# A change to a kernel

A Trainium2 kernel in raw Bass. Each change is traced through the code before it is run; then its result is given, and at the end why.

## The inputs

From the reference program:

~~~python
kernel_name = 'mk_flamingo_gated_d4_seqx_r8_6b1b33'
~~~

The reference program's inputs, by name, type and shape:

~~~text
x: float32 [4, 256, 256]
ctx_2048: float32 [4, 512, 256]
mask_BxS2_ik0: int32 [4, 512]
mask_BxS2_bk0: bool [4, 512]
g_xattn: float32 [4]
g_ffn: float32 [4]
L0_xattn_Wq: float32 [256, 256]
L0_xattn_bq: float32 [256]
L0_xattn_Wk: float32 [256, 256]
L0_xattn_bk: float32 [256]
L0_xattn_Wv: float32 [256, 256]
L0_xattn_bv: float32 [256]
L0_xattn_Wo: float32 [256, 256]
L0_xattn_bo: float32 [256]
L0_xattn_ln_gamma: float32 [256]
L0_xattn_ln_beta: float32 [256]
L0_xattn_residual_scale: float32 []
L0_ffn_gate_w: float32 [8, 256]
L0_ffn_w_gate: float32 [8, 256, 176]
L0_ffn_w_up: float32 [8, 256, 176]
L0_ffn_w_down: float32 [8, 176, 256]
L0_ffn_shgate_w: float32 [256]
L0_ffn_shw_gate: float32 [256, 352]
L0_ffn_shw_up: float32 [256, 352]
L0_ffn_shw_down: float32 [352, 256]
L1_ffn_router_w: float32 [256, 8]
L1_ffn_shared_gate: float32 [256, 256]
L1_ffn_shared_up: float32 [256, 256]
L1_ffn_shared_down: float32 [256, 256]
L1_ffn_w_gate: float32 [8, 256, 128]
L1_ffn_w_up: float32 [8, 256, 128]
L1_ffn_w_down: float32 [8, 128, 256]
L2_xattn_wq: float32 [256, 256]
L2_xattn_bq: float32 [256]
L2_xattn_wkv: float32 [512, 256]
L2_xattn_bkv: float32 [512]
L2_xattn_wp: float32 [256, 256]
L2_xattn_bp: float32 [256]
L2_ffn_up_weight: float32 [1024, 256]
L2_ffn_down_weight: float32 [256, 1024]
L2_ffn_up_scale: float32 [1024]
L2_ffn_down_scale: float32 [256]
L2_ffn_output_scale: float32 [1]
L3_xattn_context_lens: int32 [1]
L3_xattn_Wq: float32 [256, 256]
L3_xattn_bq: float32 [256]
L3_xattn_gq: float32 [256]
L3_xattn_Wk: float32 [256, 256]
L3_xattn_bk: float32 [256]
L3_xattn_gk: float32 [256]
L3_xattn_Wv: float32 [256, 256]
L3_xattn_bv: float32 [256]
L3_xattn_Wk_img: float32 [256, 256]
L3_xattn_bk_img: float32 [256]
L3_xattn_gk_img: float32 [256]
L3_xattn_Wv_img: float32 [256, 256]
L3_xattn_bv_img: float32 [256]
L3_xattn_Wo: float32 [256, 256]
L3_xattn_bo: float32 [256]
L3_ffn_gate_w: float32 [16, 256]
L3_ffn_w1: float32 [16, 352, 256]
L3_ffn_w2: float32 [16, 256, 176]
L3_ffn_shared_w1: float32 [704, 256]
L3_ffn_shared_w2: float32 [256, 352]
~~~

## The kernel

This version passes the check below. Parts that the changes do not touch are left out, as marked.

~~~python
from contextlib import ExitStack
import numpy as np
import concourse.bass as bass
from concourse import mybir
F32 = mybir.dt.float32
F32R = mybir.dt.float32r
I32 = mybir.dt.int32
U8 = mybir.dt.uint8
ACT = mybir.ActivationFunctionType
ALU = mybir.AluOpType
AX = mybir.AxisListType
P = 128
D = 256
KC = D // P
B = 4
S = 256
M = 512
T = B * S // P
QT = S // P
KT = M // P
NH = 16
HD = D // NH
NP = NH // 2
G = NH // 4
VW = HD + 1
# ... lines 26 to 39 left out
BG, BU, BS, BD, BW = 0, D, 2 * D, 2 * D + P, 3 * D + P
SU, SD, SS, SW = 0, D, 2 * D, 2 * D + 1
WQ, WK, WV, WO, WKI, WVI = range(6)
# ... lines 43 to 45 left out
NB = len(BIAS) // 2
# ... lines 47 to 85 left out
        for st in stage[lead:]:
# ... lines 87 to 97 left out
    for st in order(peak):
        if st[0] in ("tk", "tq", "re"):
# ... lines 100 to 105 left out
        elif st[0] in ("xt", "ot", "wo"):
# ... lines 107 to 109 left out
PROJ_USE = {0: 0, 1: 1, 4: 2, 5: 2, 2: 3, 3: 4}
PROJ_BANKS = (5, 2, 3)
def flamingo(nc, a, out):
    first = -(-nc.sbuf_base // 64) * 64
    top = [0]
    def at(name, offset, shape, dt=F32):
# ... lines 116 to 128 left out
    ctx_hi = sb("ctx_hi", [P, KC, B * M], F32R)
    ctx_lo = sb("ctx_lo", [P, KC, B * M], F32R)
    KREG = region(32768)
# ... lines 132 to 138 left out
    QREG = region(32768)
    qst = [at(f"queries{i}", QREG + i * 16384, [P, 2, NP, S], F32R) for i in range(2)]
# ... lines 141 to 148 left out
    PREG = region(24576)
    probs = at("probs", PREG, [P, 3, 4, 2 * S])
    ff_raw = at("ff_raw", PREG, [P, 2, BW])
# ... lines 152 to 156 left out
    ct_raw = at("ct_raw", PREG, [P, B, KC, M])
    bias_raw = at("bias_raw", PREG + 16384, [P, NB, D])
# ... lines 159 to 180 left out
    bias = sb("bias", [P, NB, D], F32R)
# ... lines 182 to 188 left out
    consts = sb("consts", [P, 12])
# ... lines 190 to 193 left out
    ident = ident_r[:, :].bitcast(F32)
    ident_raw = at("ident_raw", KREG, [P, P])
    w2_diag = at("w2_diag", KREG + 4096, [P, 4, P])
    negmax = sb("negmax", [P, 2, QT, NH, 2])
    g_all = sb("g_all", [P, 8])
# ... lines 199 to 208 left out
    mask_i = sb("mask_i", [P, B * KT], I32)
    lens_i = sb("lens_i", [P, 1], I32)
    fscale = sb("fscale", [P, 2])
    scal = sb("scal", [P, 3])
    res_scale = scal[:, 0:1]
# ... lines 214 to 216 left out
    sems = {}
# ... lines 218 to 221 left out
    def attention_events(kind, blk):
        peak = blk != 0
        turn, exchange = rings(blk, peak)
        return {"xn_done": B, "b_full": len(exchange), "b_done": len(exchange), "b_hi": 0 if blk == 2 else 2 * B,
                "pj_full": 5 * B, "kq_hi": 6 * B, "kq_st": 6 * B, "v_done": KT * B,
                "t_full": len(turn), "t_act": len(turn),
                "st_full": UNITS_OF_BATCH * B, "p_exp": UNITS_OF_BATCH * B, "p_done": 0 if peak else PARTS * B,
                "mx_full": QT * NH * B if peak else 0, "mx_done": QT * NH * B if peak else 0,
                "neg_done": B if peak else 0, "o_full": PARTS * B, "o_done": G * B,
                "on_done": QT * B if peak else 0, "ss_done": 6 * B if blk == 3 else 0,
                "kn_done": {0: 0, 2: 2 * B, 3: 6 * B}[blk],
                "pw": {0: 2 * B, 2: B, 3: 7 * B}[blk]}[kind]
    counted = {}
    def before_attention(kind, blk):
        if (kind, blk) not in counted:
            counted[kind, blk] = sum(attention_events(kind, g) for g in (0, 2, 3) if g < blk)
        return counted[kind, blk]
    ATTENTION_EVENTS = (
        "xn_done b_full b_hi b_done pj_full kq_hi kq_st ss_done kn_done v_done t_full t_act "
        "st_full p_exp p_done mx_full mx_done o_full o_done neg_done on_done pw_in pw_out").split()
    FF_EVENTS = (
        "f_xn f_xt f_hi f_lo f_rt f_cb f_ct f_cth f_ctd f_pin f_pout f_gf f_sd f_uf f_td f_cf f_hm f_hh "
        "f_hr f_dd f_w1h f_w1r f_w2h f_w2r f_acc f_gh f_gl f_re f_ree").split()
    MEMORY_EVENTS = ("c_xn c_xt c_hi c_lo c_cnh c_cnl c_sf c_mx c_pn c_tf c_th c_tl c_pv c_x c_pin c_pout "
                     "c_mr q_int q_t q_tc q_diag q_sp").split()
    LOADS = ([f"d_x{b}" for b in range(B)] + [f"d_ct{b}" for b in range(B)] + [f"d_w0{m}" for m in range(4)] +
             [f"d_w3{m}" for m in range(6)] +
# ... lines 249 to 255 stand in the diff
    chain = {"dve": 0, "pool": 0}
    def wait(eng, kind, n):
        if isinstance(n, int) and n <= 0:
            return
        eng.wait_ge(sems[kind], n)
    def link(eng, name, ins):
        chain[name] += 1
        ins.then_inc(sems[name], 1)
        eng.wait_ge(sems[name], chain[name])
    def then(ins, kind):
        ins.then_inc(sems[kind], 1)
    def passes(eng, dst, lhs, rhs, start=True, stop=True, groups=KC):
# ... lines 268 to 275 left out
    def attention(blk):
# ... lines 277 to 279 left out
        hi_steps = [e for e in sorted(exchange, key=exchange.get)
                    if e[0] == "xt" or e[0] == "ot"]
        two = blk == 3
        def w(eng, kind, n):
            if n > 0:
                eng.wait_ge(sems[kind], n + before_attention("pw" if kind[:2] == "pw" else kind, blk))
# ... lines 286 to 289 left out
        def place(b, i):
            bank = PROJ_BANKS[(5 * b + PROJ_USE[i]) % 3]
            half = D if i == 5 else 0
            return psum[:, bank, half:half + D]
# ... lines 294 to 314 left out
        def add_bias(eng, dst, mat, m=P, stop=True):
# ... lines 316 to 329 left out
        def put_turned(eng, copy, u, src, kind):
            pairs, cols = slice(4 * u[3], 4 * u[3] + 4), slice(u[2] * P, (u[2] + 1) * P)
            src = src.rearrange("p (j c) -> p j c", c=P)
# ... lines 333 to 339 left out
        def pe(eng, early):
# ... lines 341 to 346 left out
            def kv(b, kt):
                if b == 0 and kt == 0:
                    if blk == 0:
                        eng.wait_ge(sems["w0_l"], 1)
                        eng.wait_ge(sems["bias_l"], 2)
                    elif blk == 2:
                        eng.wait_ge(sems["w2_l"], 2)
                    else:
                        eng.wait_ge(sems["w3_l"], 6)
                if blk == 0 and kt == 0:
                    eng.wait_ge(sems["ct_l" if b else "ct_l0"], max(b, 1))
# ... lines 358 to 367 left out
                bank = PROJ_BANKS[(5 * b + PROJ_USE[kt]) % 3]
                then(project(mats[WV], psum[:, bank, D:2 * D], lhs), "pj_full")
            def xt(st):
# ... lines 371 to 391 left out
            def turn_stacks(st):
# ... lines 393 to 398 left out
                for n, use in enumerate(uses(st)):
                    _, _, i, h = use
                    bank = 6 + n % 2
                    if n % 2:
                        w(eng, "b_done", exchange[use])
                    else:
                        w(eng, "t_act", turn[use])
                    src = (stk[:, :, :] if use[0] == "k" else stq[:, i]).rearrange(
                        "p (j two) c -> p j (two c)", two=2)
                    for j in range(4):
                        last = eng.matmul(psum[:, bank, j * P:(j + 1) * P], src[:, 4 * h + j, :], ident_r[:, :],
                                          start=True, stop=True, skip_group_check=True)
                    then(last, "b_full" if n % 2 else "t_full")
            def dt(b, qt):
                w(eng, "o_done", G * (b + 1))
                for part in range(2 if two else 1):
                    w(eng, "b_done", exchange[("dt", b, qt, part)])
                    for g in range(G):
                        last = eng.transpose(psum[:, 7, g * P:(g + 1) * P],
                                             o_t[:, g, part * S + qt * P:part * S + (qt + 1) * P], ident)
                    then(last, "b_full")
            def ot(st):
                w(eng, "b_done", exchange[st])
                if peak:
                    w(eng, "on_done", QT * (st[1] + 1))
                for c in range(KC):
                    for qt in range(QT):
                        last = eng.transpose(psum[:, 7, c * S + qt * P:c * S + (qt + 1) * P],
                                             o_n[:, qt, c * P:(c + 1) * P], ident)
                then(last, "b_full")
            def wo(st):
                if blk == 0 and st[1] == 0:
                    eng.wait_ge(sems["w0_l"], 4)
                w(eng, "b_done", exchange[st])
                for qt in range(QT):
                    lhs = xslice(ot_hi, ot_lo, qt)
                    dst = psum[:, 7, qt * S:(qt + 1) * S]
                    last = passes(eng, dst, lhs[:1] if blk == 2 else lhs, parts(WO),
                                  stop=blk == 2)
                    if blk != 2:
# ... lines 439 to 444 stand in the diff
                        w(eng, done, last + 1)
            def scores(c, u):
# ... lines 447 to 452 left out
                for i in range(2):
                    kt = 2 * (part % 2) + i
                    last = eng.matmul(psum[:, n % 2, i * S:(i + 1) * S],
                                      kst[c % 2][:, h // 2, kt * P:(kt + 1) * P],
                                      qst[c % 2][:, h % 2, h // 2, :], start=True, stop=True,
                                      skip_group_check=True)
                then(last, "st_full")
            def maxima(b, h):
# ... lines 461 to 464 left out
                for qt in range(QT):
                    n = QT * (NH * b + h) + qt
                    w(eng, "mx_done", n - 2)
                    last = eng.matmul(psum[:, PROJ_BANKS[n % 3], :],
                                      qst[b % 2][:, h % 2, h // 2, qt * P:(qt + 1) * P],
                                      kst[b % 2][:, h // 2, :], start=True, stop=True)
                    then(last, "mx_full")
            def weigh(c, part):
                g, half = divmod(part, 2)
                n = PARTS * c + part
                if half == 0:
# ... lines 476 to 480 left out
                if half == 0:
# ... lines 482 to 520 left out
        def act(eng):
# ... lines 522 to 532 left out
            def kv(b, kt):
# ... lines 534 to 536 left out
                bank = PROJ_BANKS[(5 * b + PROJ_USE[kt]) % 3]
                src = psum[:, bank, D:2 * D].rearrange("p (h c) -> p h c", c=HD)
# ... lines 539 to 546 left out
            def stack(b, i):
# ... lines 548 to 562 left out
                src = src_of(b, i).rearrange("p (h one c) -> p h one c", one=1, c=HD)
                then(eng.activation(dst, src.to_broadcast([P, NH, 2, HD]), ACT.Copy), "kq_hi")
            def exponentials(c, u):
                n = UNITS_OF_BATCH * c + u
                w(eng, "st_full", n + 1)
                if u % 4 == 0:
                    w(eng, "o_full", n // 4 - 2)
                then(eng.activation(probs[:, n // 4 % 3, u % 4, :], psum[:, n % 2, :], ACT.Exp, scale=SCALE),
                     "p_exp")
            def evacuate(c, g):
                w(eng, "o_full", PARTS * c + 2 * (g + 1))
# ... lines 574 to 577 left out
            for st in steps:
# ... lines 579 to 585 left out
                elif st[0] in ("tk", "tq", "re"):
                    for use in uses(st)[::2]:
                        w(eng, "t_full", turn[use] + 1)
                        put_turned(eng, lambda e, dst, src: e.activation(dst, src, ACT.Copy), use,
                                   psum[:, 6, :], "t_act")
                elif st in hi_steps and blk != 2:
                    w(eng, "b_full", exchange[st] + 1)
                    dst = xt_hi if st[0] == "xt" else ot_hi
# ... lines 594 to 599 left out
        def pool_root(eng, n, src, dst, width, times=None):
            w(eng, "pw_in", n + 1)
            ins = eng.tensor_tensor(dst, src, half_neg[:, 0:width], ALU.pow)
            if times is not None:
                link(eng, "pool", ins)
                ins = eng.tensor_tensor(dst, dst, times, ALU.mult)
            then(ins, "pw_out")
# ... lines 607 to 612 stand in the diff
                    pool_root(eng, n, ve[:, 0:QT], rstd[:, 0:QT], QT)
                    n += 1
                elif two and st[0] == "kv":
# ... lines 616 to 626 left out
        def dve(eng, early):
            roots = [0]
            root_of = {}
            def dl(ins):
                link(eng, "dve", ins)
# ... lines 632 to 635 left out
            def quantize(src, qt, slot):
                sc = small[:, slot:slot + 1]
                inv = small[:, slot + 1:slot + 2]
                dl(eng.tensor_reduce(sc, src, AX.X, ALU.max, apply_absolute_value=True))
                dl(eng.tensor_scalar(sc, sc, 1.0 / 127.0, 1e-8, ALU.mult, ALU.max))
                dl(eng.reciprocal(inv, sc))
                dl(eng.tensor_scalar(src, src, inv, MAGIC, ALU.mult, ALU.add))
                return eng.tensor_scalar(src, src, -MAGIC, 127.0, ALU.add, ALU.min)
            def ln(b):
                if blk == 0 and b:
                    eng.wait_ge(sems[f"d_x{b}"], 16)
                if b:
                    w(eng, "b_full", exchange[("xt", b - 1)] + 1)
# ... lines 649 to 744 left out
                    then(eng.tensor_tensor(dst, got[:, :, 0:HD], spread, ALU.mult), "b_done")
# ... lines 746 to 761 left out
            def wo(st):
# ... lines 763 to 773 left out
                for qt in range(QT):
                    src = psum[:, 7, qt * S:(qt + 1) * S]
# ... lines 776 to 783 left out
                if blk == 0:
# ... lines 785 to 793 left out
                    w(eng, "pw_out", root_of[("wo", b)] + 1)
                    for qt in range(QT):
                        ins = eng.tensor_scalar(o_n[:, qt, :], o_n[:, qt, :], mv[:, 2 + qt, 0:1],
                                                rstd[:, 2 + qt:3 + qt], ALU.subtract, ALU.mult)
# ... lines 798 to 815 left out
            def maxima(b, h):
                for qt in range(QT):
                    n = QT * (NH * b + h) + qt
                    w(eng, "mx_full", n + 1)
                    bank = psum[:, PROJ_BANKS[n % 3], :]
                    dst = negmax[:, b % 2, qt, h, :]
                    if two:
                        eng.tensor_reduce(dst[:, 0:1], bank[:, 0:IMG], AX.X, ALU.max, negate=True)
                        ins = eng.tensor_reduce(dst[:, 1:2], bank[:, IMG:M], AX.X, ALU.max, negate=True)
                    else:
                        ins = eng.tensor_reduce(dst[:, 0:1], bank, AX.X, ALU.max, negate=True)
                    then(ins, "mx_done")
            def prepare():
                eng.memset(stk[:, :, 48:64].bitcast(F32), 0.0)
                dl(eng.memset(stq[:, :, :, 48:64].bitcast(F32), 0.0))
# ... lines 831 to 841 stand in the diff
                    if st[1] == 0:
                        prepare()
                elif st[0] == "early":
                    early(eng)
# ... lines 846 to 856 left out
                elif st[0] in ("tk", "tq", "re"):
                    for use in uses(st)[1::2]:
                        w(eng, "b_full", exchange[use] + 1)
                        put_turned(eng, lambda e, dst, src: e.tensor_copy(dst, src), use, psum[:, 7, :],
                                   "b_done")
                elif st[0] in ("xt", "ot"):
# ... lines 863 to 872 left out
    def counts(f, kind):
        n, t = 2 * TILES[f], TILES[f]
        if kind in ("f_gf", "f_hm", "f_hh", "f_hr", "f_dd"):
            return n
        if kind in ("f_w1h", "f_w2h"):
            return t
        if kind in ("f_xt", "f_hi", "f_lo"):
            return 4
        if kind in ("f_xn", "f_acc"):
            return T
        if kind in ("f_pin", "f_pout"):
# ... lines 884 to 892 left out
    def feed_forward(f):
        sign = f == 2
# ... lines 895 to 902 left out
        def w(eng, kind, n):
            if isinstance(n, int) and before(kind) + n <= 0:
                return
            eng.wait_ge(sems[kind], n + before(kind))
        def w_tile(eng, slot, j):
            eng.wait_ge(sems[f"d_ff{slot}"], (j + (before(f"f_d{slot}") + 1)) * 16)
# ... lines 909 to 935 left out
        def normalize(eng, i):
# ... lines 937 to 939 left out
            link(eng, "dve", last)
            for t in tiles_:
                last = eng.bn_aggr(mv[:, t, :], stat[:, t, :])
            link(eng, "dve", last)
# ... lines 944 to 946 left out
            for t in tiles_:
                then(eng.tensor_scalar(ff_xn[:, t, :], x[:, t, :], mv[:, t, 0:1], rstd[:, t:t + 1],
                                       ALU.subtract, ALU.mult), "f_xn")
            w(eng, "f_xn", FIRST[i + 1])
        early = (lambda eng: turn_tokens(eng, 0), lambda eng: roots(eng, 0), lambda eng: normalize(eng, 0))
        def pe(eng):
            def gate(n, slot, hf):
                w(eng, "f_hm" if sign else "f_sd", n - 1)
                lhs = [wcols(ff_wh, BG, slot)] + ([] if sign else [wcols(ff_wl, BG, slot)])
                then(passes(eng, psum[:, 4 + hf, :], lhs, tokens(hf)), "f_gf")
            def up(n, slot, hf):
                w(eng, "f_td", n)
                lhs = [wcols(ff_wh, BU, slot), wcols(ff_wl, BU, slot)]
                then(passes(eng, psum[:, 6, :], lhs, tokens(hf)), "f_uf")
# ... lines 961 to 964 left out
            def down(n, tile, slot, hf):
                w(eng, "f_hr", n + 1)
                if hf == 0:
                    w(eng, "f_w2h" if sign else "f_w2r", tile + 1)
                c0 = SD if sign else BD
                rhs = [lambda c: ff_wh[:, slot, c0:c0 + D]]
                if not sign:
                    rhs.append(lambda c: ff_wl[:, slot, 2 * D:3 * D])
                for t in range(4):
                    cols = slice(t * P, (t + 1) * P)
                    last = passes(eng, acc(4 * hf + t), [lambda c: ff_hh[:, hf, cols],
# ... lines 976 to 992 stand in the diff
                    last = passes(eng, psum[:, 0, t * EL:(t + 1) * EL],
# ... lines 994 to 999 stand in the diff
                    last = eng.transpose(psum[0:EC, 1 + t // 4, t % 4 * P:(t % 4 + 1) * P],
# ... lines 1001 to 1013 stand in the diff
                    n = tile * 2 + hf
                    if hf == 0:
                        w(eng, "f_w1h" if sign else "f_w1r", tile + 1)
                    gate(n, slot, hf)
                    down(n - 2, tile - 1, 1 - slot, hf)
                    if not sign:
                        up(n, slot, hf)
# ... lines 1021 to 1024 left out
        def act(eng):
# ... lines 1026 to 1029 left out
            def split_up(tile, slot, j):
                w_tile(eng, slot, j)
                if sign:
                    w(eng, "f_hm", tile * 2 - 2)
                    w(eng, "f_gf", tile * 2 - 2)
                    eng.activation(fscale[:, slot:slot + 1], ff_raw[:, slot, SS:SS + 1], ACT.Copy)
                    ins = eng.activation(ff_wh[:, slot, SU:SU + D], ff_raw[:, slot, SU:SU + D], ACT.Sign)
                else:
                    w(eng, "f_cf", tile * 2 - 2)
                    ins = eng.activation(ff_wh[:, slot, 0:BD], ff_raw[:, slot, 0:BD], ACT.Copy)
                then(ins, "f_w1h")
            def split_down(tile, slot):
                w(eng, "f_dd", tile * 2 - 2)
                c0 = SD if sign else BD
                then(eng.activation(ff_wh[:, slot, c0:c0 + D], ff_raw[:, slot, c0:c0 + D],
                                    ACT.Sign if sign else ACT.Copy), "f_w2h")
            def silu(n, hf):
                w(eng, "f_gf", n + 1)
                w(eng, "f_hm", n - 1)
                then(eng.activation(ff_s[:, hf, :], psum[:, 4 + hf, :], ACT.Silu), "f_sd")
            split_up(0, 0, 0)
            split_down(0, 0)
            for i in range(4):
# ... lines 1053 to 1056 left out
                if i == 1 and not sign:
                    eng.wait_ge(sems["d_gate"], 16 * (ROUTED.index(f) + 1))
                    then(eng.activation(gate_hi[:, :, :], gate_raw[:, :, :], ACT.Copy), "f_gh")
# ... lines 1060 to 1071 stand in the diff
                    then(eng.activation(combine_t[0:EC, i * HALF:(i + 1) * HALF], psum[0:EC, 1 + i, :],
                                        ACT.Copy), "f_cth")
            half_hi(0, 0)
            split_down(1, 1)
            def step(tile, slot, j, more=True):
                for hf in range(2):
                    n = tile * 2 + hf
                    if not sign:
                        silu(n, hf)
# ... lines 1081 to 1098 left out
        def pool(eng, extra=None):
            roots(eng, 1)
            if sign:
# ... lines 1102 to 1104 left out
            def lo(tile, slot):
                w(eng, "f_w1h", tile + 1)
                then(eng.tensor_tensor(ff_wl[:, slot, 0:2 * D], ff_raw[:, slot, 0:2 * D],
                                       ff_wh[:, slot, 0:2 * D].bitcast(F32), ALU.subtract), "f_w1r")
                w(eng, "f_w2h", tile + 1)
# ... lines 1110 to 1115 left out
        def dve(eng):
            def dl(ins):
                link(eng, "dve", ins)
# ... lines 1119 to 1146 left out
                    w(eng, "f_w1h", tile + 1)
# ... lines 1148 to 1150 left out
            def half_lo(n, hf):
                w(eng, "f_hh", n + 1)
                then(eng.tensor_tensor(ff_hl[:, hf, :], ff_h[:, hf, :], ff_hh[:, hf, :].bitcast(F32),
                                       ALU.subtract), "f_hr")
            def route():
                logits = psum[:, 0, 0:T * EL].rearrange("p (t e) -> p t e", e=EL)[:, :, 0:E]
                spread = lambda i: rt_s[:, i, :].rearrange("p (t one) -> p t one", one=1).to_broadcast([P, T, E])
                p_ = rt_w[:, :, 0:E]
                w(eng, "f_rt", 1)
                dl(eng.tensor_reduce(rt_s[:, 0, :], logits, AX.X, ALU.max))
                then(eng.tensor_tensor(p_, logits, spread(0), ALU.subtract), "f_re")
                w(eng, "f_ree", 1)
                dl(eng.tensor_reduce(rt_s[:, 1, :], p_, AX.X, ALU.add))
                dl(eng.reciprocal(rt_s[:, 2, :], rt_s[:, 1, :]))
                dl(eng.tensor_tensor(p_, p_, spread(2), ALU.mult))
                for t in range(T):
                    last = eng.max(rt_8[:, t, :], rt_w[:, t, :])
                dl(last)
                dl(eng.memset(rt_8[:, :, K:8], -1.0))
                for t in range(T):
                    last = eng.match_replace(out=rt_o[:, t, :], in_to_replace=rt_8[:, t, :],
                                             in_values=rt_w[:, t, :], imm_value=0.0)
                dl(last)
                ins = eng.tensor_tensor(rt_c[:, :, 0:E], p_, rt_o[:, :, 0:E], ALU.subtract)
                if f == 0:
                    dl(ins)
                    dl(eng.tensor_reduce(rt_s[:, 1, :], rt_c[:, :, 0:E], AX.X, ALU.add))
                    dl(eng.reciprocal(rt_s[:, 2, :], rt_s[:, 1, :]))
                    dl(eng.tensor_tensor(rt_c[:, :, 0:E], rt_c[:, :, 0:E], spread(2), ALU.mult))
                    dl(eng.tensor_scalar(rt_c[:, :, E], rt_c[:, :, E], 1.0, None, ALU.add))
                    ins = eng.reciprocal(rt_c[:, :, E], rt_c[:, :, E])
                then(ins, "f_cb")
                for i in range(2):
                    cols = slice(i * HALF, (i + 1) * HALF)
                    w(eng, "f_cth", i + 1)
                    then(eng.tensor_tensor(combine_t[32:32 + EC, cols], psum[0:EC, 1 + i, :],
                                           combine_t[0:EC, cols].bitcast(F32), ALU.subtract), "f_ctd")
            if sign:
                relu(0, 0, 0, 0)
# ... lines 1190 to 1197 stand in the diff
                weighted(1, 1)
            def step(tile, slot, j):
                for hf in range(2):
                    n = tile * 2 + hf
                    half_lo(n - 1, 1 - hf)
                    if sign:
# ... lines 1204 to 1209 left out
            for t in range(T):
                w(eng, "f_dd", N - 1 if t < 4 else N)
                xt_ = x[:, t, :]
                if sign:
                    dl(eng.tensor_tensor(o_n[:, t % 2, :], acc(t), rows[:, 2, :], ALU.mult))
                    ins = eng.scalar_tensor_tensor(xt_, o_n[:, t % 2, :], scal[:, 2:3], xt_, ALU.mult, ALU.add)
                else:
# ... lines 1217 to 1238 stand in the diff
            wait(eng, "c_xn", b + 1)
            wait(eng, "c_lo", b)
            for c in range(KC):
                for qt in range(QT):
                    last = eng.transpose(psum[:, 3, c * S + qt * P:c * S + (qt + 1) * P],
                                         xn[:, qt, c * P:(c + 1) * P], ident)
            then(last, "c_xt")
        def scores(i):
# ... lines 1247 to 1250 left out
            passes(eng, dst, [lambda c: xt_hi[:, c, qt * P:(qt + 1) * P],
                              lambda c: xt_lo[:, c, qt * P:(qt + 1) * P]],
                   [lambda c: ctx_hi[:, c, b * M:(b + 1) * M], lambda c: ctx_lo[:, c, b * M:(b + 1) * M]],
# ... lines 1254 to 1258 left out
        def turn_p(i):
            wait(eng, "c_pn", i + 1)
            wait(eng, "c_tl", i - 1)
            for kt in range(KT):
                last = eng.transpose(psum[:, 6 + i % 2, kt * P:(kt + 1) * P],
                                     pn[:, i % 2, kt * P:(kt + 1) * P], ident)
# ... lines 1265 to 1297 left out
    def memory_act(eng):
# ... lines 1299 to 1309 left out
        for i in range(T + 1):
            if i < T:
                wait(eng, "c_mx", i + 1)
                wait(eng, "c_tf", i - 1)
                then(eng.activation(pn[:, i % 2, :], psum[:, 4 + i % 2, :], ACT.Exp, scale=1.0 / 16.0,
                                    bias=small[:, 2 * (i % 2):2 * (i % 2) + 1],
# ... lines 1316 to 1329 left out
    def memory_dve(eng):
        def dl(ins):
            link(eng, "dve", ins)
# ... lines 1333 to 1384 left out
        for i in range(T + 2):
# ... lines 1386 to 1396 left out
            if 1 <= i <= T:
                wait(eng, "c_th", i)
                then(eng.tensor_tensor(pt_lo[:, (i - 1) % 2].rearrange("p c t -> p (c t)"),
                                       psum[:, 6 + (i - 1) % 2, :],
                                       pt_hi[:, (i - 1) % 2].rearrange("p c t -> p (c t)").bitcast(F32),
                                       ALU.subtract), "c_tl")
# ... lines 1403 to 1413 left out
                wait(eng, "c_pv", t + 1)
                then(eng.scalar_tensor_tensor(x[:, t, :], psum[:, t % 2, 0:D], small[:, 4 + t % 2:5 + t % 2],
                                              x[:, t, :], ALU.mult, ALU.add), "c_x")
# ... lines 1417 to 1425 stand in the diff
        def load(dst, src, name):
            eng.dma_start(dst, src).then_inc(sems[name], 16)
        def spread_row(dst, src, name):
            load(dst, src.rearrange("(one n) -> one n", one=1).to_broadcast([P, D]), name)
        x_rows = a["x"].rearrange("(b t p) n -> b p t n", p=P, t=QT)
# ... lines 1431 to 1449 stand in the diff
        spread_row(rows[:, 0, :], a["L0_xattn_ln_gamma"], "d_rows0")
# ... lines 1451 to 1457 stand in the diff
        eng.wait_ge(sems["beta_used"], B)
        spread_row(rows[:, 0, :], a["L2_xattn_bq"], "d_rows2")
        spread_row(rows[:, 1, :], a["L2_xattn_bp"], "d_rows2")
        load(w2_nat[:, :, :, :], a["w2_nat"], "d_w2n")
        cn_rows = a["ctx"].rearrange("(b t p) n -> b p t n", p=P, t=KT)
        for b in range(2):
            load(cn_raw[:, b], cn_rows[b], f"d_cn{b}")
# ... lines 1465 to 1476 stand in the diff
        spread_row(rows[:, 0, :], a["L3_xattn_gk_img"], "d_rows3")
        spread_row(rows[:, 1, :], a["L3_xattn_gk"], "d_rows3")
        eng.wait_ge(sems["d_rows3a"], 16)
        load(rows[0:1, 3, :], a["L3_xattn_gk_img"].rearrange("(one n) -> one n", one=1), "d_rows3")
# ... lines 1481 to 1487 stand in the diff
        for t in range(T):
            eng.wait_ge(sems["f_acc"], 3 * T + t + 1)
            load(out_rows[t], x[:, t, :], "d_out")
        eng.wait_ge(sems["d_out"], 16 * T)
    @block.gpsimd
    def _(eng):
        then(eng.memset(bias_raw[:, :, :], 0.0), "z_done")
        eng.memset(half_neg[:, :], -0.5)
        link(eng, "pool", eng.memset(values[:, :, :, :], 0.0))
        for buf in range(2):
            one = values[:, buf, 0:4, 0:NH * VW].rearrange("p s (h c) -> p s h c", c=VW)[:, :, :, HD]
            eng.memset(one, 1.0)
        eng.wait_ge(sems["d_small"], 16 * 7)
        for buf in range(2):
            mixed = values[:, buf, 4, 0:NH * VW].rearrange("p (h c) -> p h c", c=VW)[:, :, HD]
            ins = eng.tensor_copy(mixed, not_img[:, 2:3].to_broadcast([P, NH]))
        then(ins, "v_init")
        for b in range(1, B):
            eng.wait_ge(sems["ct_h"], b + 1)
            cols = slice(b * M, (b + 1) * M)
            then(eng.tensor_tensor(ctx_lo[:, :, cols], ct_raw[:, b], ctx_hi[:, :, cols].bitcast(F32),
                                   ALU.subtract), "ct_l")
        heads0[2](eng, ff[0][5][1])
        def split(mats, ready, done):
            for i, m in enumerate(mats):
                ready(i, m)
                link(eng, "pool", eng.tensor_copy(w_hi[:, m], w_raw[:, m]))
                then(eng.tensor_tensor(w_lo[:, m], w_raw[:, m], w_hi[:, m].bitcast(F32), ALU.subtract), done)
        ff[0][2](eng, extra=lambda: split((WK, WV), lambda i, m: eng.wait_ge(sems["d_w2"], 32), "w2_l"))
        memory_pool(eng)
        ff[1][5][1](eng)
        ff[1][2](eng)
        heads2[2](eng, ff[2][5][1])
        ff[2][2](eng, extra=lambda: split((WK, WKI, WV, WVI, WQ, WO),
                                          lambda i, m: eng.wait_ge(sems[f"d_w3{m}"], 16), "w3_l"))
        heads3[2](eng, ff[3][5][1])
        ff[3][2](eng)
    @block.scalar
    def _(eng):
        def w_part(m):
            eng.wait_ge(sems[f"d_w0{m}"], 16)
            then(eng.activation(w_hi[:, m], w_raw[:, m], ACT.Copy), "w0_h")
# ... lines 1530 to 1535 stand in the diff
        then(eng.activation(bias[:, :, :], bias_raw[:, :, :], ACT.Copy), "bias_h")
        w_part(WV)
        w_part(WQ)
        eng.wait_ge(sems["d_small"], 16 * 7)
        then(eng.activation(g_all[:, :], g_all[:, :], ACT.Tanh), "g_tanh")
        w_part(WO)
# ... lines 1542 to 1546 left out
        ff[0][1](eng)
        memory_act(eng)
        ff[1][1](eng)
        heads2[1](eng)
        ff[2][1](eng)
        heads3[1](eng)
        ff[3][1](eng)
    @block.vector
    def _(eng):
        def w_part(n, m):
            eng.wait_ge(sems["w0_h"], n)
            then(eng.tensor_tensor(w_lo[:, m], w_raw[:, m], w_hi[:, m].bitcast(F32), ALU.subtract), "w0_l")
        then(eng.memset(ones[:, 0:P].bitcast(F32), 1.0), "ones_done")
# ... lines 1560 to 1577 stand in the diff
        link(eng, "dve", eng.tensor_copy(lens, lens_i[:, :]))
        link(eng, "dve", eng.tensor_scalar(none, lens, 0.5, None, ALU.is_lt))
        keep = small[:, 4:8]
        link(eng, "dve", eng.tensor_scalar(keep, text_at, lens, none, ALU.is_lt, ALU.max))
        link(eng, "dve", eng.tensor_scalar(keep, keep, 1.0, -FAR, ALU.subtract, ALU.mult))
        eng.tensor_copy(aug3[:, :, 4], keep)
        for c in range(2):
            eng.tensor_copy(aug3[:, :, c], is_img)
# ... lines 1586 to 1591 stand in the diff
        link(eng, "dve", eng.tensor_tensor(scal[:, 2:3], scal[:, 1:2], g_all[:, 6:7], ALU.mult))
        eng.wait_ge(sems["d_x0"], 16)
        heads0[3](eng, ff[0][5][2])
        ff[0][3](eng)
        memory_dve(eng)
        ff[1][5][2](eng)
        ff[1][3](eng)
        eng.wait_ge(sems["d_rows2"], 32)
        heads2[3](eng, ff[2][5][2])
        eng.wait_ge(sems["d_down"], 16)
        ff[2][3](eng)
        eng.wait_ge(sems["d_rows3"], 64)
        heads3[3](eng, ff[3][5][2])
        ff[3][3](eng)
    @block.tensor
    def _(eng):
        eng.wait_ge(sems["d_small"], 16 * 7)
        eng.wait_ge(sems["ones_done"], 3)
        heads0[0](eng, ff[0][5][0])
        ff[0][0](eng)
        memory_pe(eng)
        ff[1][5][0](eng)
        ff[1][0](eng)
        heads2[0](eng, ff[2][5][0])
        ff[2][0](eng)
        heads3[0](eng, ff[3][5][0])
        ff[3][0](eng)
    ctx.close()
def kernel(**inputs):
# ... lines 1621 to 1625 left out
    def tiles_of(f, gate, up, down):
        n, spec = TILES[f], FFN[f]
        out = np.zeros((n, P, BW), np.float32)
        pad = n * P - UNITS[f]
        gate, up = (np.pad(m, ((0, 0), (0, pad))) for m in (gate, up))
# ... lines 1631 to 1675 left out
    arrays["ff0"] = tiles_of(
        0, np.concatenate([units(v["L0_ffn_w_gate"]), v["L0_ffn_shw_gate"]], 1),
        np.concatenate([units(v["L0_ffn_w_up"]), v["L0_ffn_shw_up"]], 1),
        np.concatenate([v["L0_ffn_w_down"].reshape(-1, D), v["L0_ffn_shw_down"]], 0))
    arrays["ff1"] = tiles_of(
        1, np.concatenate([units(v["L1_ffn_w_gate"]), v["L1_ffn_shared_gate"]], 1),
        np.concatenate([units(v["L1_ffn_w_up"]), v["L1_ffn_shared_up"]], 1),
        np.concatenate([v["L1_ffn_w_down"].reshape(-1, D), v["L1_ffn_shared_down"]], 0))
    H3, HS3 = FFN[3]["H"], FFN[3]["HS"]
    w1, sw1 = v["L3_ffn_w1"].transpose(0, 2, 1), v["L3_ffn_shared_w1"].T
    arrays["ff3"] = tiles_of(
        3, np.concatenate([units(w1[:, :, 0:H3]), sw1[:, 0:HS3]], 1),
        np.concatenate([units(w1[:, :, H3:]), sw1[:, HS3:]], 1),
        np.concatenate([v["L3_ffn_w2"].transpose(0, 2, 1).reshape(-1, D), v["L3_ffn_shared_w2"].T], 0))
    up, down = v["L2_ffn_up_weight"].T, v["L2_ffn_down_weight"].T
# ... lines 1691 to 1695 left out
    for name, value in arrays.items():
        value = np.ascontiguousarray(value)
        given[f"in_{name}"] = value
        aps[name] = nc.dram_tensor(f"in_{name}", value.shape, mybir.dt.from_np(value.dtype),
                                   kind="ExternalInput").ap()
# ... lines 1701 to 1704 left out
~~~

## The check

Each version is built for the chip and then run in the instruction-level simulator with its race detector on. The run must end, and the outputs must be finite and agree with the reference within bounds. A version can fail by a data race, a semaphore race, a deadlock, NaN or inf, wrong values, a read of memory that it has not written, or a refusal by the build. The simulator fills memory that was never written with NaN and refuses most reads of bytes that still belong to an earlier tile. The race detector takes semaphore waits and drains, with what follows from them, as order. Queue order serves between TensorE's matmuls and transposes, except in the row-tile case below; on another engine it does not order a compute instruction's write after an earlier compute instruction's read, whatever the distance. It also counts as data races, when nothing orders them, two engines on one PSUM bank and 32-partition quadrant, reads included; two matmuls from different row tiles of one tiling mode into one bank and quadrant; and two Pool instructions in which different Q7 cores both read or both write the same 16 partitions, the cores being counted from each operand's start partition. A wait on an engine's compute instruction covers its earlier compute instructions. Most reads of SBUF or PSUM bytes last written under another tensor's name are refused, padding included.

## Change 1, to the kernel above

~~~diff
--- before.py
+++ after.py
@@ -249,7 +249,7 @@
              ("d_small d_bias d_w2 d_w2n d_rows0 d_rows2 d_rows3 d_rows3a d_gate d_mask1 d_down d_ff0 d_ff1 "
               "d_cn0 d_cn1 d_out").split())
     START = ("v_init ct_l0 ones_done beta_used bp_used z_done g_tanh ct_h ct_l w0_h w0_l bias_h bias_l w2_l "
-             "w3_l aug_done").split()
+             "w3_l aug_done q_zeroed").split()
     CHAINS = ["dve", "pool"]
     for name in ATTENTION_EVENTS + FF_EVENTS + MEMORY_EVENTS + LOADS + START + CHAINS:
         sem(name)
@@ -439,6 +439,8 @@
                         last = add_bias(eng, dst, WO)
                 then(last, "b_full")
             def wait_turned(kind, b, h):
+                if b == 0:
+                    eng.wait_ge(sems["q_zeroed"], (0, 2, 3).index(blk) + 1)
                 for ring, done, half in ((turn, "t_act", 0), (exchange, "b_done", 1)):
                     if half == h // (NH // 2):
                         last = max(ring[(kind, b, QT - 1, half)], ring[("k", b, KT - 1, half)])
@@ -607,6 +609,12 @@
         def pool(eng, early):
             n = 0
             for st in steps:
+                if st == ("xt", 0):
+                    for buf in range(2):
+                        for half in range(2):
+                            r = 64 * (1 - half)
+                            ins = eng.memset(qst[buf][r:r + 64, half].bitcast(F32), 0.0)
+                    then(ins, "q_zeroed")
                 if st[0] == "early":
                     early(eng)
                 elif st[0] == "ln":
@@ -831,11 +839,6 @@
                 if blk == 2:
                     eng.memset(stk[:, :, 48:50].bitcast(F32), 1.0)
                 dl(eng.memset(stq[:, :, :, 52:53].bitcast(F32), 1.0))
-                for half in range(2):
-                    for buf in range(2):
-                        r = 64 * (1 - half)
-                        ins = eng.memset(qst[buf][r:r + 64, half].bitcast(F32), 0.0)
-                dl(ins)
             for st in steps:
                 if st[0] == "ln":
                     ln(st[1])
@@ -976,17 +979,13 @@
                                                          lambda c: ff_hl[:, hf, cols]],
                                   rhs, start=False, stop=False, groups=1)
                 then(last, "f_dd")
-            def clear_sums():
-                for bank in range(4):
+            def clear_sums(banks):
+                for bank in banks:
                     eng.matmul(psum[:, bank, :], zeros, ff_xh[:, 0, 0:HALF], start=True, stop=False,
                                skip_group_check=True)
             turn_tokens(eng, 1)
-            w(eng, "f_lo", 2)
-            w(eng, "f_w1h" if sign else "f_w1r", 1)
-            gate(0, 0, 0)
             w(eng, "f_lo", 4)
             if not sign:
-                up(0, 0, 0)
                 w(eng, "f_gl", 1)
                 for t in range(T):
                     cols = slice(t * P, (t + 1) * P)
@@ -994,6 +993,10 @@
                                   [lambda c: ff_xh[:, c, cols], lambda c: ff_xl[:, c, cols]],
                                   [lambda c: gate_hi[:, c, 0:EL], lambda c: gate_lo[:, c, 0:EL]])
                 then(last, "f_rt")
+            w(eng, "f_w1h" if sign else "f_w1r", 1)
+            gate(0, 0, 0)
+            if not sign:
+                up(0, 0, 0)
                 gate(1, 0, 1)
                 w(eng, "f_cb", 1)
                 for t in range(T):
@@ -1001,13 +1004,14 @@
                                          rt_c[:, t, 0:EC], ident)
                     if t % 4 == 3:
                         then(last, "f_ct")
+                clear_sums((0, 3))
                 w(eng, "f_ctd", 2)
                 spread(0, 0, 0)
-                clear_sums()
+                clear_sums((1, 2))
                 up(1, 0, 1)
                 spread(1, 0, 1)
             else:
-                clear_sums()
+                clear_sums(range(4))
                 gate(1, 0, 1)
             def step(tile, slot, j):
                 for hf in range(2):
@@ -1060,12 +1064,12 @@
             if tiles > 1:
                 split_up(1, 1, 0)
             if not sign:
-                silu(0, 0)
                 w(eng, "f_re", 1)
                 if f == 0:
                     logits = psum[:, 0, 0:T * EL].rearrange("p (t e) -> p t e", e=EL)
                     eng.activation(rt_c[:, :, E], logits[:, :, E], ACT.Exp, scale=-1.0)
                 then(eng.activation(rt_w[:, :, 0:E], rt_w[:, :, 0:E], ACT.Exp), "f_ree")
+                silu(0, 0)
                 silu(1, 1)
                 for i in range(2):
                     w(eng, "f_ct", i + 1)
@@ -1190,8 +1194,8 @@
                 relu(1, 1, 0, 0)
                 half_lo(0, 0)
             else:
+                route()
                 gated(0, 0)
-                route()
                 weighted(0, 0)
                 gated(1, 1)
                 half_lo(0, 0)
@@ -1217,22 +1221,25 @@
                     ins = eng.scalar_tensor_tensor(xt_, acc(t), g_all[:, 4 + f:5 + f], xt_, ALU.mult, ALU.add)
                 then(ins, "f_acc")
             w(eng, "f_acc", T)
+        width = SW if sign else BW
+        def load_tile(eng, blocks, tile, slot):
+            if not isinstance(tile, int) or tile > 1:
+                w(eng, "f_w2h" if sign else "f_w2r", tile - 1)
+            eng.dma_start(ff_raw[:, slot, 0:width], blocks[bass.ds(tile, 1), :, :].rearrange(
+                "one p c -> p (one c)")).then_inc(sems[f"d_ff{slot}"], 16)
+        def sp_first(eng, blocks):
+            for tile in range(2):
+                load_tile(eng, blocks, tile, tile)
         def sp(eng, blocks):
-            width = SW if sign else BW
-            free = "f_w2h" if sign else "f_w2r"
             def load(tile, slot, j):
-                w(eng, free, tile - 1)
-                eng.dma_start(ff_raw[:, slot, 0:width], blocks[bass.ds(tile, 1), :, :].rearrange(
-                    "one p c -> p (one c)")).then_inc(sems[f"d_ff{slot}"], 16)
-            load(0, 0, 0)
-            load(1, 1, 0)
+                load_tile(eng, blocks, tile, slot)
             pairs = (tiles - 2) // 2
             with eng.Fori(0, pairs) as i:
                 load(i * 2 + 2, 0, i + 1)
                 load(i * 2 + 3, 1, i + 1)
             if tiles % 2:
                 load(tiles - 1, 0, tiles // 2)
-        return pe, act, pool, dve, sp, early
+        return pe, act, pool, dve, sp, early, sp_first
     def memory_pe(eng):
         eng.wait_ge(sems["f_acc"], T)
         def turn_x(b):
@@ -1417,9 +1424,8 @@
         wait(eng, "c_x", T)
     heads0, heads2, heads3 = attention(0), attention(2), attention(3)
     ff = [feed_forward(f) for f in range(4)]
-    def attention_over(eng, blk):
-        for kind in ("o_full", "b_done"):
-            eng.wait_ge(sems[kind], before_attention(kind, blk) + attention_events(kind, blk))
+    def attention_over(eng, blk, kind):
+        eng.wait_ge(sems[kind], before_attention(kind, blk) + attention_events(kind, blk))
     block = ctx.enter_context(nc.Block())
     @block.sync
     def _(eng):
@@ -1431,19 +1437,12 @@
         load(w_raw[:, WK], a["w0"][:, WK], "d_w01")
         load(ct_raw[:, 0], a["ctx_t"][:, :, 0:M], "d_ct0")
         load(x[:, 0:QT, :], x_rows[0], "d_x0")
-        load(ident_raw[:, :], a["ident"], "d_small")
-        load(consts[:, :], a["consts"], "d_small")
         eng.wait_ge(sems["z_done"], 1)
         for i, r in enumerate((0, 32, 64, 96)):
             load(bias_raw[r:r + 1, :, :], a["biases"][i // 2:i // 2 + 1, :, :], "d_bias")
         load(w_raw[:, WV], a["w0"][:, WV], "d_w02")
         load(w_raw[:, WQ], a["w0"][:, WQ], "d_w00")
         load(w_raw[:, WO], a["w0"][:, WO], "d_w03")
-        load(mask_i[:, :], a["mask_keys"], "d_small")
-        load(lens_i[:, :], a["lens"].to_broadcast([P, 1]), "d_small")
-        load(g_all[:, :], a["gates"].to_broadcast([P, 8]), "d_small")
-        load(scal[:, 0:1], a["residual_scale"].to_broadcast([P, 1]), "d_small")
-        load(scal[:, 1:2], a["output_scale"].to_broadcast([P, 1]), "d_small")
         for b in range(1, B):
             load(ct_raw[:, b], a["ctx_t"][:, :, b * M:(b + 1) * M], f"d_ct{b}")
             load(x[:, QT * b:QT * (b + 1), :], x_rows[b], f"d_x{b}")
@@ -1451,7 +1450,9 @@
         spread_row(rows[:, 1, :], a["L0_xattn_ln_beta"], "d_rows0")
         spread_row(rows[:, 2, :], a["L2_ffn_down_scale"], "d_down")
         spread_row(rows[:, 3, :], a["L3_xattn_gk"], "d_rows3a")
-        attention_over(eng, 0)
+        attention_over(eng, 0, "o_full")
+        ff[0][6](eng, a["ff0"])
+        attention_over(eng, 0, "b_done")
         load(gate_raw[:, :, :], a["gate0"], "d_gate")
         for m in (WK, WV):
             load(w_raw[:, m], a["w2"][:, m - 1], "d_w2")
@@ -1465,12 +1466,15 @@
         ff[0][4](eng, a["ff0"])
         eng.wait_ge(sems["f_acc"], T)
         load(mask_u8[:, :, :], a["mask_row"].to_broadcast([P, B, M]), "d_mask1")
+        ff[1][6](eng, a["ff1"])
         load(gate_raw[:, :, :], a["gate1"], "d_gate")
         for b in range(2, B):
             eng.wait_ge(sems["c_cnl"], b - 1)
             load(cn_raw[:, b % 2], cn_rows[b], f"d_cn{b % 2}")
         ff[1][4](eng, a["ff1"])
-        attention_over(eng, 2)
+        attention_over(eng, 2, "o_full")
+        ff[2][6](eng, a["ff2"])
+        attention_over(eng, 2, "b_done")
         eng.wait_ge(sems["bp_used"], B)
         for m in (WK, WKI, WV, WVI, WQ, WO):
             load(w_raw[:, m], a["w3"][:, m], f"d_w3{m}")
@@ -1481,7 +1485,9 @@
         ff[2][4](eng, a["ff2"])
         eng.wait_ge(sems["f_acc"], 3 * T)
         spread_row(rows[:, 2, :], a["L3_xattn_gq"], "d_rows3")
-        attention_over(eng, 3)
+        attention_over(eng, 3, "o_full")
+        ff[3][6](eng, a["ff3"])
+        attention_over(eng, 3, "b_done")
         load(gate_raw[:, :, :], a["gate3"], "d_gate")
         ff[3][4](eng, a["ff3"])
         out_rows = out.rearrange("(t p) n -> t p n", p=P)
@@ -1530,6 +1536,11 @@
         def context(b):
             eng.wait_ge(sems[f"d_ct{b}"], 16)
             then(eng.activation(ctx_hi[:, :, b * M:(b + 1) * M], ct_raw[:, b], ACT.Copy), "ct_h")
+        for dst, src in ((ident_raw, a["ident"]), (consts, a["consts"]), (mask_i, a["mask_keys"]),
+                         (lens_i, a["lens"].to_broadcast([P, 1])), (g_all, a["gates"].to_broadcast([P, 8])),
+                         (scal[:, 0:1], a["residual_scale"].to_broadcast([P, 1])),
+                         (scal[:, 1:2], a["output_scale"].to_broadcast([P, 1]))):
+            eng.dma_start(dst if dst is scal else dst[:, :], src).then_inc(sems["d_small"], 16)
         w_part(WK)
         context(0)
         eng.wait_ge(sems["d_bias"], 64)
@@ -1560,18 +1571,6 @@
         then(eng.memset(ones[:, P:2 * P].bitcast(F32), 0.0), "ones_done")
         eng.wait_ge(sems["d_small"], 16 * 7)
         then(eng.tensor_copy(ident_r[:, :], ident_raw[:, :]), "ones_done")
-        w_part(1, WK)
-        eng.wait_ge(sems["ct_h"], 1)
-        then(eng.tensor_tensor(ctx_lo[:, :, 0:M], ct_raw[:, 0], ctx_hi[:, :, 0:M].bitcast(F32), ALU.subtract),
-             "ct_l0")
-        eng.wait_ge(sems["bias_h"], 1)
-        for r in (32, 96):
-            then(eng.tensor_tensor(bias[r:r + 1], bias_raw[r:r + 1], bias[r:r + 1].bitcast(F32),
-                                   ALU.subtract), "bias_l")
-        w_part(2, WV)
-        w_part(3, WQ)
-        w_part(4, WO)
-        eng.wait_ge(sems["d_small"], 16 * 7)
         link(eng, "dve", eng.tensor_scalar(aug0[:, :], mask_i[:, :], 0.5, 1.0, ALU.is_gt, ALU.subtract))
         link(eng, "dve", eng.tensor_scalar(aug0[:, :], aug0[:, :], -FAR, None, ALU.mult))
         lens, none = small[:, 0:1], small[:, 1:2]
@@ -1586,6 +1585,17 @@
             eng.tensor_copy(aug3[:, :, 2 + c], not_img)
         link(eng, "dve", eng.tensor_scalar(keep3[:, :], not_img, none, None, ALU.mult))
         then(eng.tensor_scalar(keep3[:, :], keep3[:, :], -1.0, 1.0, ALU.mult, ALU.add), "aug_done")
+        w_part(1, WK)
+        eng.wait_ge(sems["ct_h"], 1)
+        then(eng.tensor_tensor(ctx_lo[:, :, 0:M], ct_raw[:, 0], ctx_hi[:, :, 0:M].bitcast(F32), ALU.subtract),
+             "ct_l0")
+        eng.wait_ge(sems["bias_h"], 1)
+        for r in (32, 96):
+            then(eng.tensor_tensor(bias[r:r + 1], bias_raw[r:r + 1], bias[r:r + 1].bitcast(F32),
+                                   ALU.subtract), "bias_l")
+        w_part(2, WV)
+        w_part(3, WQ)
+        w_part(4, WO)
         eng.wait_ge(sems["aug_done"], 1)
         eng.wait_ge(sems["g_tanh"], 1)
         link(eng, "dve", eng.tensor_scalar(scal[:, 0:1], scal[:, 0:1], 0.0, 0.3, ALU.max, ALU.min))
~~~

### Trace

1. Hunks in order.
- H1: new semaphore `q_zeroed`.
- H2: TensorE `wait_turned` waits `q_zeroed >= index(blk)+1` when `b == 0`.
- H3: four memsets of `qst[buf][r:r+64, half]` on Pool at step `("xt", 0)`, then `q_zeroed`; no wait in front.
- H4: the same memsets and their `dl` leave VectorE `prepare`.
- H5: `clear_sums(banks)`; `f_lo >= 2` dropped; router passes (bank 0) now precede `gate(0,0,0)` and `up(0,0,0)`.
- H6: `clear_sums((0, 3))` before `f_ctd >= 2`, `(1, 2)` after `spread`.
- H7: ScalarE `silu(0, 0)` after the `f_ree` activation.
- H8: VectorE `route()` before `gated(0, 0)`.
- H9: `load_tile`, `sp_first`; tiles 0 and 1 of `ff_raw` lose `w(eng, free, tile - 1)`.
- H10: `attention_over` takes one kind.
- H11: seven `d_small` loads leave SP; `ff[f][6]` issued earlier.
- H12: those loads issue from ScalarE.
- H13: VectorE `aug` block moves ahead of the `w_part` block.

2. H1, H2. Pool posts one `q_zeroed` per block; TensorE waits 1, 2, 3 for blocks 0, 2, 3. Increment n+1 lies in the next attention block of the Pool program, behind feed-forward work. Can TensorE deadlock on it? The Pool reaches `("xt", 0)` after its `ln` root, which needs only VectorE's `pw_in`; no cycle.

3. H3, neighbours on Pool. The memsets run (buf 0, half 0, r 64), (0, 1, r 0), (1, 0, r 64), (1, 1, r 0). Each covers 64 partitions, Q7 cores 0 to 3 counted from the operand's start. They write different bytes (`half` and `buf` differ). The check's Q7 rule concerns different cores on the same 16 partitions; r is fixed per byte range, so any one range has one writer. This place gives no certain fault.

4. H3, what went with H4. On VectorE `prepare()` ran after `ln(0)` of the block and after all of the previous VectorE program, which ends the feed-forward with `w(eng, "f_acc", T)` and has waited on `f_dd`, `f_hh` and others. That ordered the memsets after every feed-forward and memory use of `QREG`. On Pool the last printed wait before the memsets is `w(eng, "pw_in", n + 1)` in `pool_root`, if `("ln", 0)` precedes `("xt", 0)`. `xt` turns what `ln` produced (`ln(b)` waits on `exchange[("xt", b - 1)]`), so `ln 0` comes first. `pw_in` is posted by VectorE inside `ln(0)` of this block, and a wait on an engine's compute instruction covers its earlier compute instructions. So Pool inherits VectorE's order. For block 2, `pw` counts give `B` roots; the `ln` root is among them. The aliases of `QREG` (lines 141 to 148) are left out. The order appears to carry through `pw_in`.

5. H3 against the turned-query writes. `put_turned` writes `qst` from ScalarE and VectorE in the other partition half of each `half` slab; the zero part is disjoint. Readers `scores` and `maxima` come after `wait_turned`, which now holds `q_zeroed`. Closed by H2.

6. H5, H7, H8, router order. TensorE: `f_lo >= 4`, `f_gl >= 1`, passes into bank 0, `f_rt`. VectorE: `route` waits `f_rt`, posts `f_re`; ScalarE waits `f_re`, posts `f_ree`, then `silu(0,0)` waits `f_gf >= 1`, posted by `gate(0,0,0)`, which needs `f_w1r >= 1` from Pool. `up(0,0,0)` waits `f_td >= 0` relative, `gate(1)` waits `f_sd >= 0`; neither needs `gated(0,0)`. TensorE then waits `f_cb`, posted by `route`. No cycle forms.

7. H6, `clear_sums((0, 3))` early. Bank 0 readers: VectorE logits reads before `f_re`, and for f = 0 ScalarE's `rt_c[:, :, E]` activation, before `f_ree`. `route` waits `f_ree` before posting `f_cb`, and TensorE waits `f_cb >= 1`. Bank 0 is ordered. Bank 3's earlier readers are covered by `f_lo >= 4`. Banks 1 and 2 are cleared after `f_ctd >= 2`, which follows `f_cth`. The clear covers each bank whole with `start=True`.

8. H9, H11 for f = 0, 2, 3. `ff_raw` aliases `probs` at `PREG`. `probs` is written by ScalarE exponentials (in block 0 also by VectorE's `clip`) and read by TensorE `weigh`; the final `o_full` is posted by the last `weigh`, which waited on them. `ct_raw` and `bias_raw` in `PREG` were read at start: Pool posts `ct_l`, waited by `kv`; VectorE posts `bias_l`, waited there too. Other `PREG` aliases (lines 152 to 156) are left out.

9. The dropped waits. Old `load(0)` waited `free >= before - 1`, `load(1)` waited `free >= before`: for f = 1, the previous feed-forward's reads of `ff_raw`. For f = 1, SP waits `f_acc >= T` first; `f_acc` follows `f_dd >= N`, and `down` waits `f_w2r >= tile + 1`, so all reads of f = 0 are done. For f = 2 and 3, `o_full` of the following attention lies behind TensorE's whole previous feed-forward. `d_ff` counts are unchanged: 16 per tile per slot.

10. f = 1 against the memory phase. Old: `load(0)` came after the `c_cnl` waits (`>= 1`, `>= 2`). New: tiles 0 and 1 land in `PREG` right after `f_acc >= T`, at the start of the memory phase. Does the memory phase hold a tensor in `PREG`? `ff_raw` spans `2 * BW * 4` = 2 × 896 × 4 = 7168 bytes. The old code already loaded these bytes midway through the memory phase, with only `c_cnl >= 2` behind it, while `pn`, `pt_hi`, `pt_lo` stayed live to `c_x >= T`; those therefore cannot overlap. Only a tensor dead by `c_cnl >= 2` could collide; the placement of `cn_raw` and `w2_nat` is left out. `cn_raw` slots are reloaded for b = 2, 3 next to the old loads, so they are disjoint.

11. H12. ScalarE may issue plain DMAs. `dst is scal` is false for slices, so `scal[:, 0:1][:, :]` is used, same shape. Seven increments of 16, every reader waits `16 * 7`. `ident_raw` has no prior writer at start.

12. H13. The dropped `d_small` wait repeats one two lines above. `aug` writes precede `aug_done`; `w0_l` counts 1 to 4 keep their order. `then(... "aug_done")` is still waited by VectorE before `scal`.

13. Weighing. No printed line shows an unordered pair or a cycle. The riskiest new access is the Pool memset into `qst` over bytes used by the previous phase; it is closed by `w(eng, "pw_in", n + 1)` in `pool_root`, and its readers by the `q_zeroed` wait. Second is the early `ff_raw` load for f = 1, closed against f = 0 by `f_acc >= T`. The forecast is a pass, with a data race through an unprinted alias as the likeliest alternative.

Verdict before the run: it passes the check (chance of passing: 57 in 100).

### Result

The version failed with a data race.

~~~text
RaceCondition: Serialization hazard (Pool instruction with Q7 core 4 writing SBUF partitions 64-79 then Pool instruction with Q7 core 0 writing SBUF partitions 64-79): the earlier instruction is Pool instruction #16 and engine Pool is only synchronized with Pool instructions through #7 when the current instruction issues; two Q7 cores both reading, or both writing, the same 16 SBUF partitions at the same time can corrupt data and hang the Pool engine (seen on trn2 hardware). Make the Pool engine wait for the earlier instruction's completion before it issues the current one.
Earlier instruction:
I-344 :  PL TensorTensor wait:S[pw_in]>=1 out=[dt.float32@rstd_114_set:[[8, 128], [1, 2]]] in=[dt.float32@ve_113_set:[[8, 128], [1, 2]], dt.float32@half_neg_115_set:[[8, 128], [1, 2]]] op=AluOpType.pow  update:S[pw_out]++1
Current instruction:
I-345 :  PL Memset out=[dt.float32@queries0_60_set+262144:[[4096, 64], [1, 2048]]] mode=Const constant=0 
~~~

## Trying a fix

The earlier instruction, I-344 (Pool #16), is the `pool_root` power of the first `ln`: 128 partitions, so Q7 core 4 writes 64-79. The current one, I-345, is the first `qst` memset. It starts at r = 64, and its cores count from there, so core 0 writes 64-79. Pool is synchronized only through #7. Its `pw_in` wait orders VectorE, not its own root, which posts `pw_out`. The move of the memsets to Pool set this off; step 3 compared them only with each other. The repair supplies a wait on `pw_out` before them and, for the same slip, one on `q_zeroed` before later full-height Pool work. Directly behind the `ln` root, the count `n` names the last Pool instruction whatever the left-out `kv` branch issues.

~~~diff
--- before.py
+++ after.py
@@ -610,10 +610,4 @@
             n = 0
             for st in steps:
-                if st == ("xt", 0):
-                    for buf in range(2):
-                        for half in range(2):
-                            r = 64 * (1 - half)
-                            ins = eng.memset(qst[buf][r:r + 64, half].bitcast(F32), 0.0)
-                    then(ins, "q_zeroed")
                 if st[0] == "early":
                     early(eng)
@@ -621,4 +615,12 @@
                     pool_root(eng, n, ve[:, 0:QT], rstd[:, 0:QT], QT)
                     n += 1
+                    if st[1] == 0:
+                        w(eng, "pw_out", n)
+                        for buf in range(2):
+                            for half in range(2):
+                                r = 64 * (1 - half)
+                                ins = eng.memset(qst[buf][r:r + 64, half].bitcast(F32), 0.0)
+                        then(ins, "q_zeroed")
+                        eng.wait_ge(sems["q_zeroed"], (0, 2, 3).index(blk) + 1)
                 elif two and st[0] == "kv":
                     i = PROJ[st[2]]
~~~

Both waits name posts already issued by Pool, so neither adds a cycle. `pw_out` at `n` completes every earlier Pool instruction, and `q_zeroed` completes all four memsets before core 4 touches 64-79 again. Among themselves the memsets keep one core per 16 partitions. The count rests on one `pw_out` per root, as VectorE's waits suggest. The remaining risk is a second fault hidden by this one, likely an unprinted alias of `ff_raw`, `QREG` or the early bank clears. Chance of passing: 70 in 100.

The patched version passed the check.

The pass bears out the cause: with Pool waiting on `pw_out` and then on `q_zeroed`, the check raises nothing more (it was not run on a chip). These are real completion waits, so the patch cures the fault. The memsets stay on Pool, now right behind the first `ln` root; Pool's run-ahead past them is given up. No run tested either wait alone. That the left-out lines of `pool` post one `pw_out` for each step of `n`, and in each block as many as the `"pw"` table gives, is inferred and not read.

## Why change 1 failed

The rule is the check's: two unsynchronised Pool instructions may not have different Q7 cores both reading, or both writing, the same 16 partitions, and which bytes they touch there does not matter. Before the change these memsets ran on VectorE, where no Q7 core is involved.

The Trainium skill (GPSIMD Engine Reference) agrees that consecutive Pool instructions are no barrier between cores. The message reports that the overlap can corrupt data and hang the Pool engine, as seen on trn2 hardware.

The trace in hindsight. Step 3 went wrong. Headed "neighbours on Pool", it compared the four memsets only with each other and rested on "r is fixed per byte range, so any one range has one writer". That reads a partition rule as a byte rule. It had the means to see more: it counted the cores "from the operand's start", but never set that count beside the 128-partition `rstd` write.

Step 4 placed `pool_root` directly in front but examined only its wait. Step 13's "No printed line shows an unordered pair or a cycle" is false: the printed `tensor_tensor` and the first memset are such a pair. Its "closed by `w(eng, "pw_in", n + 1)`" concerns only the bytes used by the previous phase and is not what failed: that wait precedes the `tensor_tensor` and orders Pool after VectorE, not after its own write. The printed `then(ins, "pw_out")` had no Pool wait behind it before the memsets. No step visited the Pool instruction after the memsets.

The second risk named, the early `ff_raw` load for f = 1, stays in the patched version; the simulator raised nothing there, which settles nothing about the chip.

To carry over. When an instruction is moved onto Pool, count the Q7 cores from the start partition of each operand and compare them with the Pool instructions before and after it, reads with reads and writes with writes, whatever tensors they touch. Where different cores meet on 16 partitions, look for a wait on the completion of the earlier Pool instruction or of a later one that covers it; a wait on another engine serves if that engine's instruction is itself ordered after that completion.
